# A change to a kernel

A Trainium2 kernel in raw Bass. Each change is traced through the code before it is run; then its result is given, and at the end why.

## The inputs

From the reference program:

~~~python
kernel_name = 'mk_decoder_postln_d1_seqx_r8_3b9038'
~~~

The reference program's inputs, by name, type and shape:

~~~text
x: float32 [4, 256, 256]
itok_BxS_13_99985: int32 [4, 256]
ctx_2048: float32 [4, 256, 256]
L0_attn_Wq: float32 [64, 256]
L0_attn_Wk: float32 [64, 256]
L0_attn_Wv: float32 [256, 256]
L0_attn_Wo: float32 [256, 256]
L0_ffn_Wr: float32 [256, 4]
L0_ffn_br: float32 [4]
L0_ffn_Wg: float32 [4, 256, 1024]
L0_ffn_Wu: float32 [4, 256, 1024]
L0_ffn_Wd: float32 [4, 1024, 256]
~~~

## The kernel

This version passes the check below. Parts that the changes do not touch are left out, as marked.

~~~python
from contextlib import ExitStack
import numpy as np
import concourse.bass as bass
from concourse import mybir
ALU = mybir.AluOpType
ACT = mybir.ActivationFunctionType
AX = mybir.AxisListType
F32 = mybir.dt.float32
F32R = mybir.dt.float32r
BF16 = mybir.dt.bfloat16
I32 = mybir.dt.int32
P = 128
D = 256
DK = D // P
BATCH, SEQ = 4, 256
TOKENS = BATCH * SEQ
CHUNKS = TOKENS // P
RANK = 64
E = 4
# ... lines 20 to 22 left out
NQ = 4
FQ = F // NQ
T = (TOKENS + E * (P - 1)) // P
EPS = 1e-5
FAR = float(1 << 20)
TOK, LOG, ROW = D, D + 1, 264
# ... lines 29 to 31 left out
RING = 6
PIECE = 512
GU = DK * 2 * FQ
# ... lines 35 to 42 stand in the diff
        def sb(name, shape, dt=F32):
            return ctx.enter_context(nc.sbuf_tensor(name, shape, dt))
        def sem(name):
            return ctx.enter_context(nc.semaphore(name))
        w_hi = sb("w_hi", [P, 2 * E * CHUNK], F32R)
        w_lo = sb("w_lo", [P, 2 * E * CHUNK], F32R)
        xr = sb("xr", [P, T * 2 * D], F32R)
        hT = sb("hT", [P, 2, 2, FQ], F32R)
        stage = sb("stage", [P, SLOTS, CHUNK])
        arena = sb("arena", [P, 9984])
        rows = sb("rows", [P, T, ROW])
# ... lines 54 to 60 stand in the diff
        ones = sb("ones", [P, P], BF16)
        ids = sb("ids", [P, CHUNKS], I32)
        wr = sb("wr", [P, DK, E])
        br = sb("br", [1, E])
        one_row = sb("one_row", [1, P])
        tok = sb("tok", [P, CHUNKS])
        tile_no = sb("tile_no", [P, T])
        fill = sb("fill", [P, E, CHUNKS])
        prio = sb("prio", [P, E])
        base2 = sb("base2", [P, E])
# ... lines 71 to 73 left out
        m1 = sb("m1", [P, CHUNKS, E], BF16)
        m1cum = sb("m1cum", [P, CHUNKS + 1, E], BF16)
        pos1 = sb("pos1", [P, CHUNKS, E])
        slot1f = sb("slot1f", [P, CHUNKS])
# ... lines 78 to 84 stand in the diff
        far = sb("far", [P, T])
        gt = sb("gt", [P, E, CHUNKS])
        ntile = sb("ntile", [P, E])
# ... lines 88 to 91 left out
        expert = sb("expert", [P, T])
        begun = sb("begun", [P, T])
        blk = sb("blk", [P, T])
        off1 = sb("off1", [P, T], I32)
# ... lines 96 to 101 left out
        stats = sb("stats", [P, 2, 6])
        mv = sb("mv", [P, 2, 2, 2])
        rstd = sb("rstd", [P, 2, 2])
        lmax = sb("lmax", [P, 1])
        lw = sb("lw", [P, E])
        lwmax = sb("lwmax", [P, 1])
# ... lines 108 to 119 left out
        woT = awt[:, 768:768 + DK * D].rearrange("p (k n) -> p k n", k=DK)
        wvo = carve(DK * D).rearrange("p (k n) -> p k n", k=DK)
        zt = carve(2 * 2 * D).rearrange("p (b c d) -> p b c d", b=2, c=2)
        at = carve(2 * 2 * SEQ).rearrange("p (b i j) -> p b i j", b=2, i=2)
# ... lines 124 to 131 stand in the diff
        def x2s(t, part):
            o = t * 2 * D + part * D
# ... lines 134 to 140 stand in the diff
            sem(n) for n in ("d_aqk", "d_avo", "d_xT0", "d_xT", "d_x", "d_ids", "d_wr"))
        d_init1, d_init2 = sem("d_init1"), sem("d_init2")
        d_chunk = [sem(f"d_chunk{i}") for i in range(SLOTS)]
        d_rows = [sem(f"d_rows{t}") for t in range(T)]
        d_scat = [sem(f"d_scat{i}") for i in range(RING)]
        consts = sem("consts")
        pad_ready = sem("pad_ready")
        wvo_done, wvo_copied = sem("wvo_done"), sem("wvo_copied")
        m1_ready, r1_done, route1 = sem("m1_ready"), sem("r1_done"), sem("route1")
        qk_done, z_done, s_done, t_done, o_done = (sem(n) for n in ("qk_done", "z_done", "s_done", "t_done", "o_done"))
        qk_copied, z_copied, exp_done, aT_copied = (sem(n) for n in ("qk_copied", "z_copied", "exp_done", "aT_copied"))
        negmax_ready, o_read = sem("negmax_ready"), sem("o_read")
        var_ready, rstd_ready, row_ready = sem("var_ready"), sem("rstd_ready"), sem("row_ready")
        split_hi, split_lo = sem("split_hi"), sem("split_lo")
        dve_step = sem("dve_step")
        x_done, xhi_done, xlo_done, g_done = (sem(n) for n in ("x_done", "xhi_done", "xlo_done", "g_done"))
# ... lines 157 to 164 stand in the diff
        LN1, LN2, LN3 = 0, BATCH, BATCH + T
        def scat(n):
            return d_scat[n % RING], 16 * (n // RING + 1)
# ... lines 168 to 172 left out
            return N_CTX + q * E + e
        def piece_list(n):
            got = []
# ... lines 176 to 183 stand in the diff
                    got.append((src, w_hi[:, o:o + PIECE], w_lo[:, o:o + PIECE]))
            return got
        all_pieces = [(n, i) + p for n in range(N_CTX + NQ * E) for i, p in enumerate(piece_list(n))]
# ... lines 187 to 193 left out
        items = [(q, t) for q in range(NQ) for t in range(T)]
        block = ctx.enter_context(nc.Block())
        @block.sync
        def _(sp):
            xT_rows = xT_in.rearrange("p (k n) -> p k n", k=DK)
            sp.dma_start(awt[:, 0:QKW], aw[:, 0:QKW]).then_inc(d_aqk, 16)
            sp.dma_start(xT[:, :, 0:SEQ], xT_rows[:, :, 0:SEQ]).then_inc(d_xT0, 16)
            sp.dma_start(awt[:, QKW:], aw[:, QKW:]).then_inc(d_avo, 16)
            sp.dma_start(xT[:, :, SEQ:], xT_rows[:, :, SEQ:]).then_inc(d_xT, 16)
            sp.wait_ge(pad_ready, 1)
            sp.dma_start(scr1.rearrange("(p r) c -> p r c", p=P),
                         padrow[:].unsqueeze(1).broadcast_to([P, T, ROW])).then_inc(d_init1, 16)
            sp.dma_start(xn, x_in.rearrange("p (c d) -> p c d", c=CHUNKS)).then_inc(d_x, 16)
            def load_chunk(n):
                if n >= SLOTS:
                    sp.wait_ge(split_lo, pieces_to(n - SLOTS + 1))
                src = ctx_in[:, n * CTX_CHUNK:(n + 1) * CTX_CHUNK] if n < N_CTX else wffn_in[n - N_CTX]
# ... lines 211 to 218 stand in the diff
            load_chunk(SLOTS + 1)
            for n in range(CHUNKS):
                sp.wait_ge(*scat(n))
            for t in range(T):
                sp.dma_start(rows[:, t, :], scr1[t * P:(t + 1) * P, :]).then_inc(d_rows[t], 16)
# ... lines 224 to 226 left out
            for n in range(CHUNKS, CHUNKS + T):
                sp.wait_ge(*scat(n))
            sp.wait_ge(tables, 2)
            for t in range(T):
                r = sp.value_load(row2[0:1, t:t + 1], min_val=0, max_val=(BLOCKS2 - 1) * P)
                sp.dma_start(rows[:, t, :], scr2[bass.ds(r, P), :]).then_inc(d_rows[t], 16)
            for n in range(N_CTX + 7, N_CTX + NQ * E):
                load_chunk(n)
            for n in range(CHUNKS + T, CHUNKS + 2 * T):
                sp.wait_ge(*scat(n))
        @block.gpsimd
        def _(pool):
            def const(ins):
                ins.then_inc(consts, 1)
                const.n += 1
            const.n = 0
            g = nc.gpsimd
            const(g.memset(padrow[:], 0.0))
            const(g.memset(ident[:], 1.0))
# ... lines 246 to 251 stand in the diff
            const(g.iota(tile_no[:], pattern=[[1, T]], base=0, channel_multiplier=0,
                         allow_small_or_imprecise_dtypes=True))
            const(g.iota(fill[:], pattern=[[0, E], [P, CHUNKS]], base=0, channel_multiplier=0,
# ... lines 255 to 259 left out
            pool.wait_ge(consts, const.n)
            g.memset(padrow[:, TOK:TOK + 1], FAR).then_inc(pad_ready, 1)
# ... lines 262 to 265 left out
            def split(k):
                _, _, src, hi, lo = all_pieces[k]
                pool.wait_ge(split_hi, k + 1)
                g.tensor_tensor(out=lo, in0=src, in1=hi.bitcast(F32), op=ALU.subtract).then_inc(split_lo, 1)
            def root(n, buf, width):
                pool.wait_ge(var_ready, n + 1)
                g.tensor_tensor(out=rstd[:, buf, 0:width], in0=mv[:, buf, 0:width, 1], in1=mhalf[:, 0:width],
                                op=ALU.pow).then_inc(rstd_ready, 1)
            pool.wait_ge(route1, 1)
            pool.wait_ge(d_init1, 16)
            done = 0
            for b in range(BATCH):
                root(LN1 + b, b % 2, 2)
                for i in range(2):
                    c = 2 * b + i
                    pool.wait_ge(row_ready, c + 1)
                    g.indirect_dma_start(out=scr1, out_offset=bass.IndirectOffsetOnAxis(ap=slot1[:, c:c + 1], axis=0),
                                         in_=ring[:, c % RING, :], in_offset=None, bounds_check=T * P - 1,
                                         oob_is_err=False).then_inc(d_scat[c % RING], 16)
# ... lines 285 to 297 stand in the diff
                if done < CTX_PIECES + Q_PIECES:
                    split(done)
                    done += 1
            assert done == CTX_PIECES + Q_PIECES
# ... lines 302 to 306 left out
            for t in range(T):
                n = CHUNKS + T + t
                root(LN3 + t, t % 2, 1)
                pool.wait_ge(out_ready, t + 1)
# ... lines 311 to 314 left out
        def _(pe):
            mm, tr = nc.tensor.matmul, nc.tensor.transpose
            def split_mm(dst, xhi, xlo, whi, wlo, start, stop):
                mm(dst, xhi, whi, start=start, stop=False)
                mm(dst, xhi, wlo, start=False, stop=False)
                return mm(dst, xlo, whi, start=False, stop=stop)
            def qk_of(b):
                if b >= 1:
                    pe.wait_ge(qk_copied, 2 * b)
                for k in range(DK):
                    last = mm(pQK[:, 0:SEQ], wqk[:, k, :], xT[:, k, b * SEQ:(b + 1) * SEQ],
                              start=k == 0, stop=k == DK - 1)
                last.then_inc(qk_done, 1)
# ... lines 328 to 330 left out
            pe.wait_ge(d_avo, 16)
            for d in range(DK):
                for k in range(DK):
# ... lines 334 to 345 stand in the diff
                pe.wait_ge(wvo_copied, 1)
                if b >= 1:
                    pe.wait_ge(z_copied, b)
                for i in range(2):
                    for k in range(DK):
                        o = b * SEQ + i * P
                        last = mm(pZ[:, i * D:(i + 1) * D], xT[:, k, o:o + P], wvo[:, k, :],
                                  start=k == 0, stop=k == DK - 1)
                last.then_inc(z_done, 1)
# ... lines 355 to 357 left out
                for i in range(2):
                    last = mm(pS[b % 2][:, i * SEQ:(i + 1) * SEQ], qk[:, b % 2, 0, i * P:(i + 1) * P],
                              qk[:, b % 2, 1, :], start=True, stop=True)
                last.then_inc(s_done, 1)
            def back(b):
# ... lines 363 to 365 left out
                for j in range(2):
                    for i in range(2):
                        last = tr(pT[:, j * SEQ + i * P:j * SEQ + (i + 1) * P],
                                  at[:, b % 2, i, j * P:(j + 1) * P], ident[:])
                last.then_inc(t_done, 1)
# ... lines 371 to 374 left out
                for i in range(2):
                    for j in range(2):
                        last = mm(pO[:, i * D:(i + 1) * D], aT[:, b % 2, j, i * P:(i + 1) * P],
                                  zt[:, b % 2, j, :], start=j == 0, stop=j == 1)
                last.then_inc(o_done, 1)
            front(0)
            pe.wait_ge(d_xT, 16)
            for b in range(BATCH):
# ... lines 383 to 391 stand in the diff
                if t >= 1:
                    pe.wait_ge(xlo_done, t)
                for k in range(DK):
                    last = tr(pX[:, k * P:(k + 1) * P], rows[:, t, k * P:(k + 1) * P], ident[:])
                last.then_inc(x_done, 1)
            def up(t):
                pe.wait_ge(xlo_done, t + 1)
                if t >= 1:
# ... lines 400 to 407 stand in the diff
                pe.wait_ge(h_done, t + 1)
                if t >= 1:
                    pe.wait_ge(hlo_done, t)
                for k in range(DK):
                    last = tr(pH[:, k * P:(k + 1) * P], hid[:, t % 2, k * P:(k + 1) * P], ident[:])
                last.then_inc(ht_done, 1)
            def down(t):
                pe.wait_ge(hlo_done, t + 1)
                if t >= 1:
# ... lines 417 to 440 stand in the diff
                    pe.wait_ge(slot_ready, t)
# ... lines 442 to 457 stand in the diff
                    pe.wait_ge(xlo_done, T + t - 1)
                for k in range(DK):
                    last = tr(fX[t % 2][:, k * P:(k + 1) * P], rows[:, t, k * P:(k + 1) * P], ident[:])
                last.then_inc(x_done, 1)
# ... lines 462 to 465 left out
            def fup(j):
# ... lines 467 to 473 left out
                off = w_off(j)
                for k in range(DK):
                    w = bass.ds(off + ((q % 2) * E * CHUNK + k * 2 * FQ), 2 * FQ)
                    last = split_mm(fA[j % 2][:, :], x2s(t, 0)[:, k * P:(k + 1) * P], x2s(t, 1)[:, k * P:(k + 1) * P],
                                    w_hi[:, w], w_lo[:, w], k == 0, k == DK - 1)
                last.then_inc(g_done, 1)
            def fth(j):
# ... lines 481 to 483 left out
                for k in range(FQ // P):
                    last = tr(fH[j % 2][:, k * P:(k + 1) * P], hid[:, (T + j) % 2, k * P:(k + 1) * P], ident[:])
                last.then_inc(ht_done, 1)
            def fdown(j):
# ... lines 488 to 492 left out
                off = offs.pop(j)
                for k in range(FQ // P):
                    w = bass.ds(off + ((q % 2) * E * CHUNK + GU + k * D), D)
                    last = split_mm(fY[j % 2][:, 0:D], hT[:, b, 0, k * P:(k + 1) * P], hT[:, b, 1, k * P:(k + 1) * P],
# ... lines 497 to 508 left out
                if i >= 2:
                    fdown(i - 2)
        @block.scalar
# ... lines 512 to 517 stand in the diff
                    act.wait_ge(s_done, b - 1)
                for w in range(2):
                    a(qk[:, b % 2, w, :], pQK[w * RANK:(w + 1) * RANK, 0:SEQ], ACT.Copy).then_inc(qk_copied, 1)
# ... lines 521 to 523 left out
                a(zt[:, b % 2, :, :].rearrange("p c d -> p (c d)"), pZ[:, :], ACT.Copy).then_inc(z_copied, 1)
# ... lines 525 to 531 left out
            def split(k):
                n, _, src, hi, _ = all_pieces[k]
                act.wait_ge(d_chunk[n % SLOTS], 16 * (n // SLOTS + 1))
                if n >= chunk_of(2, 0):
                    act.wait_ge(y_done, T + ((n - N_CTX) // E - 1) * T)
                a(hi, src, ACT.Copy).then_inc(split_hi, 1)
            front(0)
            exps(0)
            done = 0
            for b in range(BATCH):
                if b + 1 < BATCH:
                    front(b + 1)
                    exps(b + 1)
                act.wait_ge(t_done, b + 1)
# ... lines 546 to 551 stand in the diff
                act.wait_ge(x_done, t + 1)
                if t >= 2:
                    act.wait_ge(g_done, t - 1)
                a(x1T(t, 0), pX[:, 0:D], ACT.Copy).then_inc(xhi_done, 1)
            def silu(t):
# ... lines 557 to 576 stand in the diff
                    split(done)
                    done += 1
            def fxhi(t):
                act.wait_ge(x_done, T + t + 1)
                if t == 0:
                    act.wait_ge(y_done, T)
                a(x2s(t, 0), fX[t % 2][:, 0:D], ACT.Copy).then_inc(xhi_done, 1)
            def fsilu(j):
                act.wait_ge(g_done, T + j + 1)
                act.wait_ge(h_done, T + j - 1)
                a(gate[:, (T + j) % 2, :], fA[j % 2][:, 0:FQ], ACT.Silu).then_inc(silu_done, 1)
            def fhhi(j):
                act.wait_ge(ht_done, T + j + 1)
                act.wait_ge(y_done, T + j - 1)
# ... lines 591 to 603 stand in the diff
                        for k in quarter_pieces(q + 1, t):
                            split(k)
                if i == T:
                    a(lexp[:], rows[:, :, LOG:LOG + E], ACT.Exp).then_inc(lexp_done, 1)
        @block.vector
        def _(dve):
            v = nc.vector
            steps = [0]
            def step(ins):
# ... lines 613 to 619 stand in the diff
                for e in range(1, E):
                    step(v.tensor_tensor(out=first[:, e:e + 1], in0=first[:, e - 1:e], in1=ntile[:, e - 1:e], op=ALU.add))
                step(v.tensor_tensor(out=past[:], in0=tile_no[:].unsqueeze(2).broadcast_to([P, T, E]),
                                     in1=first[:].unsqueeze(1).broadcast_to([P, T, E]), op=ALU.is_ge))
# ... lines 624 to 630 stand in the diff
            step(v.tensor_copy(idf[:], ids[:]))
            for e in range(1, E):
                step(v.tensor_scalar(out=ge1[:, e, :], in0=idf[:], scalar1=float(e * PER_EXPERT), scalar2=None,
                                     op0=ALU.is_ge))
            step(v.tensor_tensor(out=m1[:].rearrange("p c e -> p e c"), in0=ge1[:, 0:E, :], in1=ge1[:, 1:E + 1, :],
                                 op=ALU.subtract))
            for c in range(CHUNKS):
                v.tensor_tensor(out=m1cum[:, c + 1, :], in0=m1cum[:, c, :], in1=m1[:, c, :],
                                op=ALU.add).then_inc(m1_ready, 1)
# ... lines 640 to 649 stand in the diff
                                 in1=first128[:].unsqueeze(1).broadcast_to([P, CHUNKS, E]), op=ALU.add))
# ... lines 651 to 656 stand in the diff
                v.tensor_scalar(out=negmax[:, b % 2, :], in0=negmax[:, b % 2, :], scalar1=-1.0, scalar2=None,
                                op0=ALU.mult).then_inc(negmax_ready, 1)
            def norm(n, buf, i, row, done):
                dve.wait_ge(rstd_ready, n + 1)
                v.tensor_scalar(out=row, in0=row, scalar1=mv[:, buf, i, 0:1], scalar2=rstd[:, buf, i:i + 1],
                                op0=ALU.subtract, op1=ALU.mult).then_inc(done, 1)
            def moments(buf, width, rowsof):
                for i in range(width):
                    step(v.bn_stats(stats[:, i, :], rowsof[i]))
                for i in range(width):
                    step(v.bn_aggr(mv[:, buf, i, :], stats[:, i, :]))
                v.tensor_scalar(out=mv[:, buf, 0:width, 1], in0=mv[:, buf, 0:width, 1], scalar1=EPS, scalar2=None,
                                op0=ALU.add).then_inc(var_ready, 1)
            maxes(0)
            dve.wait_ge(d_x, 16)
            for b in range(BATCH):
# ... lines 673 to 676 left out
                for i in range(2):
                    c = 2 * b + i
                    if c >= RING:
                        dve.wait_ge(*scat(c - RING))
                    v.tensor_copy(ring[:, c % RING, TOK:TOK + 1], tok[:, c:c + 1])
                    v.memset(ring[:, c % RING, LOG:ROW], 0.0)
                    v.scalar_tensor_tensor(out=ring[:, c % RING, 0:D], in0=pO[:, i * D:(i + 1) * D],
                                           scalar=rinv[:, b % 2, i:i + 1], in1=xn[:, c, :],
                                           op0=ALU.mult, op1=ALU.add).then_inc(o_read, 1)
                dve.wait_ge(o_read, 2 * (b + 1))
# ... lines 687 to 692 stand in the diff
                dve.wait_ge(xhi_done, t + 1)
                if t >= 2:
                    dve.wait_ge(g_done, t - 1)
                v.tensor_tensor(out=x1T(t, 1), in0=pX[:, 0:D], in1=x1T(t, 0).bitcast(F32),
                                op=ALU.subtract).then_inc(xlo_done, 1)
            def hidden(t):
# ... lines 699 to 755 stand in the diff
            step(v.tensor_tensor(out=begun[:], in0=tile_no[:], in1=begun[:], op=ALU.subtract))
            step(v.scalar_tensor_tensor(out=blk[:], in0=expert[:], scalar=float(REGION // P), in1=begun[:],
                                        op0=ALU.mult, op1=ALU.add))
            v.tensor_scalar(out=row2[:], in0=blk[:], scalar1=float(P), scalar2=None, op0=ALU.mult).then_inc(tables, 1)
            def fxlo(t):
                dve.wait_ge(xhi_done, T + t + 1)
                v.tensor_tensor(out=x2s(t, 1), in0=fX[t % 2][:, 0:D], in1=x2s(t, 0).bitcast(F32),
                                op=ALU.subtract).then_inc(xlo_done, 1)
            def fhidden(j):
                dve.wait_ge(silu_done, T + j + 1)
                dve.wait_ge(ht_done, T + j - 1)
                v.tensor_tensor(out=hid[:, (T + j) % 2, :], in0=fA[j % 2][:, FQ:2 * FQ], in1=gate[:, (T + j) % 2, :],
                                op=ALU.mult).then_inc(h_done, 1)
# ... lines 769 to 789 left out
            def finish(t):
                n = CHUNKS + T + t
                dve.wait_ge(*scat(n - RING))
                dve.wait_ge(y_done, T + len(items) - T + t + 1)
                r = ring[:, n % RING, 0:D]
                v.scalar_tensor_tensor(out=r, in0=fY[(len(items) - T + t) % 2][:, 0:D], scalar=topw[:, t:t + 1],
                                       in1=acc[:, t, :], op0=ALU.mult, op1=ALU.add).then_inc(y_read, 1)
# ... lines 797 to 803 stand in the diff
                if i + 2 < T:
                    fxlo(i + 2)
                if i < len(items):
# ... lines 807 to 817 left out
def kernel(**inputs):
    import concourse.bacc as bacc
    from concourse.bass_utils import run_bass_kernel_spmd
    def rows_first(a, k):
        n = a.shape[-1]
        return np.ascontiguousarray(a.reshape(k, P, n).transpose(1, 0, 2).reshape(P, k * n))
# ... lines 824 to 826 left out
    ctx = np.asarray(inputs["ctx_2048"])
    wg, wu, wd = (np.asarray(inputs[f"L0_ffn_W{c}"]) for c in "gud")
    aw = np.concatenate([rows_first(np.concatenate([wq, wk], 0).T, DK), rows_first(wv, DK), rows_first(wo.T, DK)], 1)
# ... lines 830 to 836 left out
    arrays = {
        "in_attn_w": np.ascontiguousarray(aw),
        "in_xT": rows_first(x.T, DK),
        "in_x_tok": rows_first(x, CHUNKS),
        "in_ids": np.ascontiguousarray(np.asarray(inputs["itok_BxS_13_99985"]).reshape(CHUNKS, P).T),
# ... lines 842 to 847 stand in the diff
    args = [nc.dram_tensor(n, a.shape, mybir.dt.from_np(a.dtype), kind="ExternalInput").ap() for n, a in arrays.items()]
    out = nc.dram_tensor("out_tokens", (TOKENS, D), F32, kind="ExternalOutput").ap()
    route_kernel(nc, *args, out)
    got = run_bass_kernel_spmd(nc, [arrays], core_ids=[0]).results[0]["out_tokens"]
    return got.reshape(BATCH, SEQ, D)
~~~

## The check

Each version is built for the chip and then run in the instruction-level simulator with its race detector on. The run must end, and the outputs must be finite and agree with the reference within bounds. A version can fail by a data race, a semaphore race, a deadlock, NaN or inf, wrong values, a read of memory that it has not written, or a refusal by the build. The simulator fills memory that was never written with NaN and refuses most reads of bytes that still belong to an earlier tile.

## Change 1, to the kernel above

~~~diff
--- before.py
+++ after.py
@@ -35,8 +35,9 @@
 CHUNK = GU + (FQ // P) * D
 SLOTS = 3
 CTX_CHUNK = (E // 2) * DK * D
+CW = E + D + E
 N_CTX = 2
-def route_kernel(nc, aw, xT_in, x_in, ids_in, wr_in, br_in, ctx_in, wffn_in, out):
+def route_kernel(nc, aw, xT_in, x_in, ids_in, wr_in, br_in, ctx_in, ctxn_in, wffn_in, out):
     scr1 = nc.dram_tensor("x1_sorted", (T * P, ROW), F32).ap()
     scr2 = nc.dram_tensor("x2_sorted", (BLOCKS2 * P, ROW), F32).ap()
     with ExitStack() as ctx:
@@ -54,7 +55,14 @@
         ring = sb("ring", [P, RING, ROW])
         gate = sb("gate", [P, 2, FQ])
         hid = sb("hid", [P, 2, FQ])
-        x2T = sb("x2T", [P, D])
+        ones_f = sb("ones_f", [P, P])
+        wrc = sb("wrc", [P, DK, E])
+        br_all = sb("br_all", [P, E])
+        x1logit = sb("x1logit", [P, 2, E])
+        rawlogit = sb("rawlogit", [P, 2, E])
+        logit = sb("logit", [P, E])
+        nmr = sb("nmr", [P, 2])
+        fill2 = sb("fill2", [P, E, CHUNKS])
         padrow = sb("padrow", [P, ROW])
         ident = sb("ident", [P, P])
         below = sb("below", [P, P], BF16)
@@ -78,7 +86,7 @@
         slot1 = sb("slot1", [P, CHUNKS], I32)
         m2 = sb("m2", [P, T, E], BF16)
         m2cum = sb("m2cum", [P, T + 1, E], BF16)
-        pos2 = sb("pos2", [P, 2, E])
+        pos2 = sb("pos2", [P, E])
         slot2f = sb("slot2f", [P, T])
         slot2 = sb("slot2", [P, T], I32)
         valid = sb("valid", [P, T])
@@ -124,8 +132,10 @@
         aT = carve(2 * 2 * SEQ).rearrange("p (b j i) -> p b j i", b=2, j=2)
         qk = carve(2 * 2 * SEQ).rearrange("p (b w i) -> p b w i", b=2, w=2)[0:RANK]
         acc = arena[:, 0:T * D].rearrange("p (t d) -> p t d", t=T)
-        ctx_hi, ctx_lo = xr[:, 0:E * DK * D], xr[:, E * DK * D:2 * E * DK * D]
-        X1T = 2 * E * DK * D
+        X1T = 2 * E * DK * CW
+        ctx_hi, ctx_lo = xr[:, 0:X1T // 2], xr[:, X1T // 2:X1T]
+        ctx_hi4, ctx_lo4 = (c.rearrange("p (e k n) -> p e k n", e=E, k=DK) for c in (ctx_hi, ctx_lo))
+        ctxn = w_hi[:, E * CHUNK:E * CHUNK + E * DK * D].bitcast(F32).rearrange("p (e k f) -> p e k f", e=E, k=DK)
         def x1T(t, part):
             o = X1T + (t % 2) * 2 * D + part * D
             return xr[:, o:o + D]
@@ -134,7 +144,8 @@
             return xr[:, o:o + D]
         bank = [ctx.enter_context(nc.psum_tensor(f"bank{i}", [P, 512], F32)) for i in range(8)]
         pQK, pZ, pS, pT, pO, pR1, pW = bank[0], bank[1], bank[2:4], bank[4], bank[5], bank[6], bank[7]
-        pX, pG, pH, pY, pC, pL, pR = bank[0], bank[1], bank[2], bank[3], bank[4], bank[5], bank[6]
+        pX, pG, pH, pY, pL, pR = bank[0], bank[1], bank[2], bank[3], bank[5], bank[6]
+        pWrSum, pBr, pM = pO[:, 0:E], pO[:, 8:8 + E], pR1[:, 160:160 + E * DK * E]
         fX = [bank[0], bank[7]]
         fA, fH, fY = [bank[1], bank[5]], [bank[2], bank[6]], [bank[3], bank[4]]
         d_aqk, d_avo, d_xT0, d_xT, d_x, d_ids, d_wr = (
@@ -157,8 +168,11 @@
         silu_done, h_done, ht_done, hhi_done, hlo_done = (
             sem(n) for n in ("silu_done", "h_done", "ht_done", "hhi_done", "hlo_done"))
         y_done, y_read = sem("y_done"), sem("y_read")
-        x2_ready, c_done, c_copied = sem("x2_ready"), sem("c_done"), sem("c_copied")
-        l_done, mask_ready, r_done, slot_ready = (sem(n) for n in ("l_done", "mask_ready", "r_done", "slot_ready"))
+        d_ctxn = sem("d_ctxn")
+        br_done, wrc_ready, m_done, router_hi, router_lo = (
+            sem(n) for n in ("br_done", "wrc_ready", "m_done", "router_hi", "router_lo"))
+        x2_ready, nmr_ready = sem("x2_ready"), sem("nmr_ready")
+        mask_ready, r_done, slot_ready = (sem(n) for n in ("mask_ready", "r_done", "slot_ready"))
         n_done, tables = sem("n_done"), sem("tables")
         lexp_done, topw_ready = sem("lexp_done"), sem("topw_ready")
         out_ready = sem("out_ready")
@@ -176,8 +190,9 @@
             for i in range(pieces(n)):
                 src = stage[:, n % SLOTS, i * PIECE:(i + 1) * PIECE]
                 if n < N_CTX:
-                    o = n * CTX_CHUNK + i * PIECE
-                    got.append((src, ctx_hi[:, o:o + PIECE], ctx_lo[:, o:o + PIECE]))
+                    e = n * (E // 2) + i
+                    got.append((src.rearrange("p (k d) -> p k d", k=DK), ctx_hi4[:, e, :, E:E + D],
+                                ctx_lo4[:, e, :, E:E + D]))
                 else:
                     q, e = divmod(n - N_CTX, E)
                     o = ((q % 2) * E + e) * CHUNK + i * PIECE
@@ -211,8 +226,7 @@
                 sp.dma_start(stage[:, n % SLOTS, 0:pieces(n) * PIECE], src).then_inc(d_chunk[n % SLOTS], 16)
             for n in range(SLOTS):
                 load_chunk(n)
-            sp.dma_start(wr[:], wr_in.rearrange("p (k n) -> p k n", k=DK)).then_inc(d_wr, 16)
-            sp.dma_start(br[:], br_in).then_inc(d_wr, 16)
+            sp.dma_start(ctxn, ctxn_in.rearrange("p (e k f) -> p e k f", e=E, k=DK)).then_inc(d_ctxn, 16)
             sp.dma_start(scr2.rearrange("(p r) c -> p r c", p=P),
                          padrow[:].unsqueeze(1).broadcast_to([P, BLOCKS2, ROW])).then_inc(d_init2, 16)
             load_chunk(SLOTS)
@@ -246,6 +260,7 @@
             const(g.memset(below[:], 1.0))
             const(g.memset(ones[:], 1.0))
             const(g.memset(one_row[:], 1.0))
+            const(g.memset(ones_f[:], 1.0))
             const(g.memset(mhalf[:], -0.5))
             const(g.iota(tok[:], pattern=[[P, CHUNKS]], base=0, channel_multiplier=1,
                          allow_small_or_imprecise_dtypes=True))
@@ -285,13 +300,14 @@
                 split(done)
                 done += 1
             pool.wait_ge(d_init2, 16)
-            for i in range(T + 4):
+            for i in range(T + 3):
                 if 1 <= i <= T:
                     root(LN2 + i - 1, (i - 1) % 2, 1)
-                if 4 <= i:
-                    t = i - 4
+                if 3 <= i:
+                    t = i - 3
                     n = CHUNKS + t
                     pool.wait_ge(slot_ready, t + 1)
+                    pool.wait_ge(x2_ready, t + 1)
                     g.indirect_dma_start(out=scr2, out_offset=bass.IndirectOffsetOnAxis(ap=slot2[:, t:t + 1], axis=0),
                                          in_=ring[:, n % RING, :], in_offset=None, bounds_check=E * REGION - 1,
                                          oob_is_err=False).then_inc(d_scat[n % RING], 16)
@@ -334,12 +350,26 @@
                     last = mm(pW[:, d * D:(d + 1) * D], wv[:, k, d * P:(d + 1) * P], woT[:, k, :],
                               start=k == 0, stop=k == DK - 1)
             last.then_inc(wvo_done, 1)
-            pe.wait_ge(consts, 13)
+            pe.wait_ge(consts, 14)
             pe.wait_ge(m1_ready, CHUNKS)
             R1 = pR1[:, 0:CHUNKS * E]
             mm(R1, below[:], m1[:].rearrange("p c e -> p (c e)"), start=True, stop=False)
             mm(R1, ones[:], m1cum[:, 0:CHUNKS, :].rearrange("p c e -> p (c e)"), start=False, stop=True)
             mm(pR1[:, 64:64 + E], ones[:], m1cum[:, CHUNKS, :], start=True, stop=True).then_inc(r1_done, 1)
+            pe.wait_ge(d_wr, 32)
+            for k in range(DK):
+                mm(pWrSum, ones_f[:], wr[:, k, :], start=k == 0, stop=k == DK - 1)
+            mm(pBr, one_row[:], br[:], start=True, stop=True).then_inc(br_done, 1)
+            def ctx_router():
+                pe.wait_ge(d_ctxn, 16)
+                pe.wait_ge(wrc_ready, 1)
+                for e in range(E):
+                    for f in range(DK):
+                        o = (e * DK + f) * E
+                        for k in range(DK):
+                            last = mm(pM[:, o:o + E], ctxn[:, e, k, f * P:(f + 1) * P], wrc[:, k, :],
+                                      start=k == 0, stop=k == DK - 1)
+                last.then_inc(m_done, 1)
             def front(b):
                 if b >= 1:
                     qk_of(b)
@@ -383,9 +413,11 @@
                 if b + 1 < BATCH:
                     front(b + 1)
                 back(b)
+                if b == 1:
+                    ctx_router()
             offs = {}
             def ctx_off(t):
-                offs[t] = pe.value_load(off1[0:1, t:t + 1], min_val=0, max_val=(E - 1) * DK * D)
+                offs[t] = pe.value_load(off1[0:1, t:t + 1], min_val=0, max_val=(E - 1) * DK * CW)
                 return offs[t]
             def tx(t):
                 pe.wait_ge(d_rows[t], 16)
@@ -400,8 +432,8 @@
                     pe.wait_ge(h_done, t)
                 off = ctx_off(t)
                 for k in range(DK):
-                    w = bass.ds(off + k * D, D)
-                    last = split_mm(pG[:, 0:D], x1T(t, 0)[:, k * P:(k + 1) * P], x1T(t, 1)[:, k * P:(k + 1) * P],
+                    w = bass.ds(off + k * CW, E + D)
+                    last = split_mm(pG[:, 0:E + D], x1T(t, 0)[:, k * P:(k + 1) * P], x1T(t, 1)[:, k * P:(k + 1) * P],
                                     ctx_hi[:, w], ctx_lo[:, w], k == 0, k == DK - 1)
                 last.then_inc(g_done, 1)
             def th(t):
@@ -417,24 +449,10 @@
                     pe.wait_ge(y_read, t)
                 off = offs.pop(t)
                 for k in range(DK):
-                    w = bass.ds(off + k * D, D)
-                    last = split_mm(pY[:, 0:D], hT[:, t % 2, 0, k * P:(k + 1) * P], hT[:, t % 2, 1, k * P:(k + 1) * P],
+                    w = bass.ds(off + (k * CW + E), D + E)
+                    last = split_mm(pY[:, 0:D + E], hT[:, t % 2, 0, k * P:(k + 1) * P], hT[:, t % 2, 1, k * P:(k + 1) * P],
                                     ctx_hi[:, w], ctx_lo[:, w], k == 0, k == DK - 1)
                 last.then_inc(y_done, 1)
-            def tc(t):
-                pe.wait_ge(x2_ready, t + 1)
-                if t >= 1:
-                    pe.wait_ge(c_copied, t)
-                for k in range(DK):
-                    last = tr(pC[:, k * P:(k + 1) * P], ring[:, (CHUNKS + t) % RING, k * P:(k + 1) * P], ident[:])
-                last.then_inc(c_done, 1)
-            def logits(t):
-                pe.wait_ge(c_copied, t + 1)
-                if t >= 1:
-                    pe.wait_ge(mask_ready, t)
-                for k in range(DK):
-                    mm(pL[:, 0:E], x2T[:, k * P:(k + 1) * P], wr[:, k, :], start=k == 0, stop=False)
-                mm(pL[:, 0:E], one_row[:], br[:], start=False, stop=True).then_inc(l_done, 1)
             def rank(t):
                 pe.wait_ge(mask_ready, t + 1)
                 if t >= 1:
@@ -442,16 +460,14 @@
                 mm(pR[:, 0:E], below[:], m2[:, t, :], start=True, stop=False)
                 mm(pR[:, 0:E], ones[:], m2cum[:, t, :], start=False, stop=True).then_inc(r_done, 1)
             pe.wait_ge(split_lo, CTX_PIECES)
+            pe.wait_ge(router_lo, 2)
             pe.wait_ge(tables, 1)
-            pe.wait_ge(d_wr, 32)
             tx(0)
-            for i in range(T + 4):
-                for stage_of, t in ((tx, i + 1), (up, i), (down, i - 1), (logits, i - 3), (rank, i - 4),
-                                    (tc, i - 2), (th, i)):
+            for i in range(T + 2):
+                for stage_of, t in ((tx, i + 1), (up, i), (down, i - 1), (th, i), (rank, i - 2)):
                     if 0 <= t < T and not (stage_of is tx and t == 0):
                         stage_of(t)
-            pe.wait_ge(slot_ready, T)
-            mm(pR[:, 0:E], ones[:], m2cum[:, T, :], start=True, stop=True).then_inc(n_done, 1)
+            mm(pL[:, 0:E], ones[:], m2cum[:, T, :], start=True, stop=True).then_inc(n_done, 1)
             def ftx(t):
                 pe.wait_ge(d_rows[t], 32)
                 if t >= 2:
@@ -512,6 +528,8 @@
         def _(act):
             a = nc.scalar.activation
             act.dma_start(ids[:], ids_in).then_inc(d_ids, 16)
+            act.dma_start(wr[:], wr_in.rearrange("p (k n) -> p k n", k=DK)).then_inc(d_wr, 16)
+            act.dma_start(br[:], br_in).then_inc(d_wr, 16)
             def front(b):
                 act.wait_ge(qk_done, b + 1)
                 if b >= 2:
@@ -546,6 +564,14 @@
                 if b >= 2:
                     act.wait_ge(o_done, b - 1)
                 a(aT[:, b % 2, :, :].rearrange("p j i -> p (j i)"), pT[:, :], ACT.Copy).then_inc(aT_copied, 1)
+                if b == 2:
+                    act.wait_ge(wrc_ready, 1)
+                    for e in range(E):
+                        last = a(ctx_hi4[:, e, :, 0:E], wrc[:], ACT.Copy)
+                    last.then_inc(router_hi, 1)
+                    act.wait_ge(m_done, 1)
+                    a(ctx_hi4[:, :, :, E + D:CW], pM.rearrange("p (e k n) -> p e k n", e=E, k=DK),
+                      ACT.Copy).then_inc(router_hi, 1)
                 split(done)
                 done += 1
             def xhi(t):
@@ -557,20 +583,20 @@
                 act.wait_ge(g_done, t + 1)
                 if t >= 2:
                     act.wait_ge(h_done, t - 1)
-                a(gate[:, t % 2, :], pG[:, 0:D], ACT.Silu).then_inc(silu_done, 1)
-            def evac(t):
-                act.wait_ge(c_done, t + 1)
-                if t >= 1:
-                    act.wait_ge(l_done, t)
-                a(x2T[:], pC[:, 0:D], ACT.Copy).then_inc(c_copied, 1)
+                a(gate[:, t % 2, :], pG[:, E:E + D], ACT.Silu).then_inc(silu_done, 1)
             def hhi(t):
                 act.wait_ge(ht_done, t + 1)
                 if t >= 2:
                     act.wait_ge(y_done, t - 1)
                 a(hT[:, t % 2, 0, :], pH[:, 0:D], ACT.Copy).then_inc(hhi_done, 1)
+            def norm_row(n, buf, row, done):
+                act.wait_ge(nmr_ready, n + 1)
+                a(row, row, ACT.Identity, bias=nmr[:, buf:buf + 1], scale=rstd[:, buf, 0:1]).then_inc(done, 1)
+            def norm2(t):
+                norm_row(t, t % 2, ring[:, (CHUNKS + t) % RING, 0:D], x2_ready)
             xhi(0)
             for i in range(T + 2):
-                for stage_of, t in ((xhi, i + 1), (silu, i), (evac, i - 2), (hhi, i)):
+                for stage_of, t in ((xhi, i + 1), (silu, i), (norm2, i - 2), (hhi, i)):
                     if 0 <= t < T and not (stage_of is xhi and t == 0):
                         stage_of(t)
                 if done < CTX_PIECES + Q_PIECES:
@@ -591,13 +617,16 @@
                 a(hT[:, (T + j) % 2, 0, :], fH[j % 2][:, 0:FQ], ACT.Copy).then_inc(hhi_done, 1)
             fxhi(0)
             fxhi(1)
-            for i in range(len(items) + 1):
+            for i in range(len(items) + 3):
                 if i + 2 < T:
                     fxhi(i + 2)
                 if i < len(items):
                     fsilu(i)
-                if i >= 1:
+                if 1 <= i <= len(items):
                     fhhi(i - 1)
+                t = i - 3 - (len(items) - T)
+                if t >= 0:
+                    norm_row(T + t, t % 2, ring[:, (CHUNKS + T + t) % RING, 0:D], out_ready)
                 if i < len(items):
                     q, t = items[i]
                     if q + 1 < NQ:
@@ -613,7 +642,13 @@
                 steps[0] += 1
                 ins.then_inc(dve_step, 1)
                 dve.wait_ge(dve_step, steps[0])
-            def tile_tables(count_bank, col):
+            def mark(ins):
+                steps[0] += 1
+                ins.then_inc(dve_step, 1)
+                return steps[0]
+            def after(n):
+                dve.wait_ge(dve_step, n)
+            def tile_tables(count_bank, col, fill):
                 step(v.tensor_tensor(out=gt[:], in0=count_bank[:, col:col + E].unsqueeze(2).broadcast_to([P, E, CHUNKS]),
                                      in1=fill[:], op=ALU.is_gt))
                 step(v.tensor_reduce(out=ntile[:], in_=gt[:], axis=AX.X, op=ALU.add))
@@ -624,7 +659,6 @@
                 step(v.tensor_reduce(out=expert[:], in_=past[:, :, 1:E], axis=AX.X, op=ALU.add))
             step(v.memset(first[:], 0.0))
             step(v.memset(m1cum[:], 0.0))
-            step(v.memset(m2cum[:], 0.0))
             step(v.memset(ge1[:], 0.0))
             step(v.memset(ge1[:, 0, :], 1.0))
             dve.wait_ge(d_ids, 16)
@@ -640,10 +674,10 @@
                 dve.wait_ge(m1_ready, c + 1)
             dve.wait_ge(wvo_done, 1)
             v.tensor_copy(wvo.rearrange("p k n -> p (k n)"), pW[:, :]).then_inc(wvo_copied, 1)
-            dve.wait_ge(consts, 13)
+            dve.wait_ge(consts, 14)
             dve.wait_ge(r1_done, 1)
-            tile_tables(pR1, 64)
-            v.tensor_scalar(out=off1[:], in0=expert[:], scalar1=float(DK * D), scalar2=None,
+            tile_tables(pR1, 64, fill)
+            v.tensor_scalar(out=off1[:], in0=expert[:], scalar1=float(DK * CW), scalar2=None,
                             op0=ALU.mult).then_inc(tables, 1)
             step(v.tensor_scalar(out=first128[:], in0=first[:], scalar1=float(P), scalar2=None, op0=ALU.mult))
             step(v.tensor_tensor(out=pos1[:], in0=pR1[:, 0:CHUNKS * E].rearrange("p (c e) -> p c e", e=E),
@@ -651,6 +685,13 @@
             step(v.tensor_tensor(out=pos1[:], in0=pos1[:], in1=m1[:], op=ALU.mult))
             step(v.tensor_reduce(out=slot1f[:], in_=pos1[:], axis=AX.X, op=ALU.add))
             v.tensor_copy(slot1[:], slot1f[:]).then_inc(route1, 1)
+            v.tensor_scalar(out=m2cum[:, 0, :], in0=base2[:], scalar1=1.0 / P, scalar2=None, op0=ALU.mult)
+            v.tensor_tensor(out=fill2[:], in0=fill[:], in1=base2[:].unsqueeze(2).broadcast_to([P, E, CHUNKS]),
+                            op=ALU.add)
+            dve.wait_ge(br_done, 1)
+            v.scalar_tensor_tensor(out=wrc[:], in0=pWrSum.unsqueeze(1).broadcast_to([P, DK, E]), scalar=-1.0 / D,
+                                   in1=wr[:], op0=ALU.mult, op1=ALU.add).then_inc(wrc_ready, 1)
+            v.tensor_copy(br_all[:], pBr)
             def maxes(b):
                 dve.wait_ge(s_done, b + 1)
                 step(v.reduce_max(negmax[:, b % 2, :], pS[b % 2][:, :].rearrange("p (i j) -> p i j", i=2), AX.X))
@@ -687,6 +728,13 @@
                 moments(b % 2, 2, [ring[:, (2 * b + i) % RING, 0:D] for i in range(2)])
                 for i in range(2):
                     norm(LN1 + b, b % 2, i, ring[:, (2 * b + i) % RING, 0:D], row_ready)
+                if b == 2:
+                    dve.wait_ge(router_hi, 2)
+                    v.tensor_tensor(out=ctx_lo4[:, :, :, 0:E], in0=wrc[:].unsqueeze(1).broadcast_to([P, E, DK, E]),
+                                    in1=ctx_hi4[:, :, :, 0:E].bitcast(F32), op=ALU.subtract).then_inc(router_lo, 1)
+                    v.tensor_tensor(out=ctx_lo4[:, :, :, E + D:CW], in0=pM.rearrange("p (e k n) -> p e k n", e=E, k=DK),
+                                    in1=ctx_hi4[:, :, :, E + D:CW].bitcast(F32),
+                                    op=ALU.subtract).then_inc(router_lo, 1)
             def ring_of(t):
                 return (CHUNKS + t) % RING
             def xlo(t):
@@ -699,57 +747,95 @@
                 dve.wait_ge(silu_done, t + 1)
                 if t >= 2:
                     dve.wait_ge(ht_done, t - 1)
-                v.tensor_tensor(out=hid[:, t % 2, :], in0=pG[:, 0:D], in1=gate[:, t % 2, :],
+                v.tensor_copy(x1logit[:, t % 2, :], pG[:, 0:E])
+                v.tensor_tensor(out=hid[:, t % 2, :], in0=pG[:, E:E + D], in1=gate[:, t % 2, :],
                                 op=ALU.mult).then_inc(h_done, 1)
             def hlo(t):
                 dve.wait_ge(hhi_done, t + 1)
                 v.tensor_tensor(out=hT[:, t % 2, 1, :], in0=pH[:, 0:D], in1=hT[:, t % 2, 0, :].bitcast(F32),
                                 op=ALU.subtract).then_inc(hlo_done, 1)
-            def resid(t):
-                dve.wait_ge(y_done, t + 1)
-                dve.wait_ge(*scat(CHUNKS + t - RING))
-                r = ring[:, ring_of(t), 0:D]
-                ins = v.tensor_tensor(out=r, in0=pY[:, 0:D], in1=rows[:, t, 0:D], op=ALU.add)
-                ins.then_inc(y_read, 1)
-                dve.wait_ge(y_read, t + 1)
-                v.tensor_copy(ring[:, ring_of(t), TOK:TOK + 1], rows[:, t, TOK:TOK + 1])
-                moments(t % 2, 1, [r])
-            def norm2(t):
-                norm(LN2 + t, t % 2, 0, ring[:, ring_of(t), 0:D], x2_ready)
             def validity():
                 for t in range(T):
                     dve.wait_ge(d_rows[t], 16)
                 step(v.tensor_scalar(out=valid[:], in0=rows[:, :, TOK], scalar1=float(TOKENS), scalar2=None,
                                      op0=ALU.is_lt))
                 step(v.tensor_scalar(out=far[:], in0=valid[:], scalar1=-FAR, scalar2=FAR, op0=ALU.mult, op1=ALU.add))
-            def mask(t):
-                dve.wait_ge(l_done, t + 1)
-                step(v.reduce_max(lmax[:], pL[:, 0:E], AX.X))
-                lm = ring[:, ring_of(t), LOG:LOG + E]
-                step(v.tensor_scalar(out=lm, in0=pL[:, 0:E], scalar1=lmax[:], scalar2=None, op0=ALU.subtract))
-                step(v.scalar_tensor_tensor(out=lw[:], in0=lm, scalar=0.0, in1=prio[:], op0=ALU.is_ge, op1=ALU.mult))
-                step(v.reduce_max(lwmax[:], lw[:], AX.X))
-                step(v.tensor_scalar(out=m2[:, t, :], in0=lw[:], scalar1=lwmax[:], scalar2=valid[:, t:t + 1],
-                                     op0=ALU.is_equal, op1=ALU.mult))
-                v.tensor_tensor(out=m2cum[:, t + 1, :], in0=m2cum[:, t, :], in1=m2[:, t, :],
-                                op=ALU.add).then_inc(mask_ready, 1)
-            def slot(t):
-                dve.wait_ge(r_done, t + 1)
-                step(v.tensor_tensor(out=pos2[:, 0, :], in0=pR[:, 0:E], in1=base2[:], op=ALU.add))
-                step(v.tensor_tensor(out=pos2[:, 1, :], in0=pos2[:, 0, :], in1=m2[:, t, :], op=ALU.mult))
-                step(v.reduce_sum(slot2f[:, t:t + 1], pos2[:, 1, :], AX.X))
-                v.tensor_scalar(out=slot2[:, t:t + 1], in0=slot2f[:, t:t + 1], scalar1=far[:, t:t + 1], scalar2=None,
-                                op0=ALU.add).then_inc(slot_ready, 1)
+            def in_phase2(t):
+                return 0 <= t < T
             xlo(0)
-            for i in range(T + 4):
-                if i == 3:
+            for i in range(T + 3):
+                r, m, s = i - 1, i - 2, i - 3
+                if i == 2:
                     validity()
-                for stage_of, t in ((xlo, i + 1), (hidden, i), (resid, i - 1), (hlo, i), (norm2, i - 1),
-                                    (mask, i - 3), (slot, i - 4)):
-                    if 0 <= t < T and not (stage_of is xlo and t == 0):
-                        stage_of(t)
+                if in_phase2(m):
+                    dve.wait_ge(rstd_ready, LN2 + m + 1)
+                    dve.wait_ge(y_read, m + 1)
+                    v.scalar_tensor_tensor(out=nmr[:, m % 2:m % 2 + 1], in0=mv[:, m % 2, 0, 0:1], scalar=-1.0,
+                                           in1=rstd[:, m % 2, 0:1], op0=ALU.mult, op1=ALU.mult).then_inc(nmr_ready, 1)
+                    m_logit = mark(v.scalar_tensor_tensor(out=logit[:], in0=rawlogit[:, m % 2, :],
+                                                          scalar=rstd[:, m % 2, 0:1], in1=br_all[:],
+                                                          op0=ALU.mult, op1=ALU.add))
+                if in_phase2(s):
+                    dve.wait_ge(r_done, s + 1)
+                    s_own = mark(v.tensor_tensor(out=pos2[:], in0=pR[:, 0:E], in1=m2[:, s, :], op=ALU.mult))
+                if in_phase2(i + 1):
+                    xlo(i + 1)
+                if in_phase2(m):
+                    after(m_logit)
+                    m_max = mark(v.reduce_max(lmax[:], logit[:], AX.X))
+                if in_phase2(s):
+                    after(s_own)
+                    s_sum = mark(v.reduce_sum(slot2f[:, s:s + 1], pos2[:], AX.X))
+                if in_phase2(i):
+                    hidden(i)
+                lm = ring[:, ring_of(m), LOG:LOG + E]
+                if in_phase2(m):
+                    after(m_max)
+                    m_rel = mark(v.tensor_scalar(out=lm, in0=logit[:], scalar1=lmax[:], scalar2=None,
+                                                 op0=ALU.subtract))
+                if in_phase2(s):
+                    after(s_sum)
+                    v.tensor_scalar(out=slot2[:, s:s + 1], in0=slot2f[:, s:s + 1], scalar1=far[:, s:s + 1],
+                                    scalar2=None, op0=ALU.add).then_inc(slot_ready, 1)
+                row = ring[:, ring_of(r), 0:D]
+                if in_phase2(r):
+                    dve.wait_ge(y_done, r + 1)
+                    dve.wait_ge(h_done, r + 1)
+                    dve.wait_ge(*scat(CHUNKS + r - RING))
+                    v.tensor_tensor(out=rawlogit[:, r % 2, :], in0=pY[:, D:D + E], in1=x1logit[:, r % 2, :], op=ALU.add)
+                    v.tensor_tensor(out=row, in0=pY[:, 0:D], in1=rows[:, r, 0:D], op=ALU.add).then_inc(y_read, 1)
+                if in_phase2(m):
+                    after(m_rel)
+                    m_prio = mark(v.scalar_tensor_tensor(out=lw[:], in0=lm, scalar=0.0, in1=prio[:],
+                                                         op0=ALU.is_ge, op1=ALU.mult))
+                if in_phase2(r):
+                    v.tensor_copy(ring[:, ring_of(r), TOK:TOK + 1], rows[:, r, TOK:TOK + 1])
+                    dve.wait_ge(y_read, r + 1)
+                    r_stats = mark(v.bn_stats(stats[:, 0, :], row))
+                if in_phase2(m):
+                    after(m_prio)
+                    m_top = mark(v.reduce_max(lwmax[:], lw[:], AX.X))
+                if in_phase2(r):
+                    after(r_stats)
+                    r_mv = mark(v.bn_aggr(mv[:, r % 2, 0, :], stats[:, 0, :]))
+                if in_phase2(m):
+                    after(m_top)
+                    m_one = mark(v.tensor_scalar(out=m2[:, m, :], in0=lw[:], scalar1=lwmax[:],
+                                                 scalar2=valid[:, m:m + 1], op0=ALU.is_equal, op1=ALU.mult))
+                if in_phase2(r):
+                    after(r_mv)
+                    v.tensor_scalar(out=mv[:, r % 2, 0:1, 1], in0=mv[:, r % 2, 0:1, 1], scalar1=EPS, scalar2=None,
+                                    op0=ALU.add).then_inc(var_ready, 1)
+                if in_phase2(m):
+                    after(m_one)
+                    if m >= 1:
+                        dve.wait_ge(mask_ready, m)
+                    v.tensor_tensor(out=m2cum[:, m + 1, :], in0=m2cum[:, m, :], in1=m2[:, m, :],
+                                    op=ALU.add).then_inc(mask_ready, 1)
+                if in_phase2(i):
+                    hlo(i)
             dve.wait_ge(n_done, 1)
-            tile_tables(pR, 0)
+            tile_tables(pL, 0, fill2)
             step(v.tensor_scalar(out=off2[:], in0=expert[:], scalar1=float(CHUNK), scalar2=None, op0=ALU.mult))
             step(v.tensor_tensor(out=pastf[:], in0=past[:], in1=first[:].unsqueeze(1).broadcast_to([P, T, E]), op=ALU.mult))
             step(v.reduce_max(begun[:], pastf[:], AX.X))
@@ -797,7 +883,11 @@
                 dve.wait_ge(y_read, len(items) + t + 1)
                 moments(t % 2, 1, [r])
             def finish_norm(t):
-                norm(LN3 + t, t % 2, 0, ring[:, (CHUNKS + T + t) % RING, 0:D], out_ready)
+                dve.wait_ge(rstd_ready, LN3 + t + 1)
+                if t >= 2:
+                    dve.wait_ge(out_ready, t - 1)
+                v.scalar_tensor_tensor(out=nmr[:, t % 2:t % 2 + 1], in0=mv[:, t % 2, 0, 0:1], scalar=-1.0,
+                                       in1=rstd[:, t % 2, 0:1], op0=ALU.mult, op1=ALU.mult).then_inc(nmr_ready, 1)
             fxlo(0)
             fxlo(1)
             for i in range(len(items) + 3):
@@ -842,6 +932,7 @@
         "in_wr": rows_first(np.asarray(inputs["L0_ffn_Wr"]), DK),
         "in_br": np.ascontiguousarray(np.asarray(inputs["L0_ffn_br"]).reshape(1, E)),
         "in_ctxT": np.ascontiguousarray(ctxT),
+        "in_ctx": np.concatenate([rows_first(ctx[e], DK) for e in range(E)], 1),
         "in_w_ffn": np.ascontiguousarray(np.stack(chunks)),
     }
     nc = bacc.Bacc("TRN2", target_bir_lowering=False, num_devices=1)
~~~

### Trace

1. Hunks in order.
 - CW=264 and a new `ctxn_in` argument.
 - `x2T` replaced by `ones_f`, `wrc`, `br_all`, `x1logit`, `rawlogit`, `logit`, `nmr`, `fill2`. `pos2` shrinks.
 - `X1T` and the ctx layout in `xr` widen. `ctxn` aliases `w_hi`. `pWrSum`/`pBr` sit in bank 5, `pM` in bank 6, and `pC` goes.
 - Semaphores swapped; `piece_list` targets `ctx_hi4`.
 - SP loads `ctxn`; ACT now loads wr and br.
 - Pool gains a const, loops T+3, and waits `x2_ready`.
 - PE: consts 14, column sums, `ctx_router`, wider up/down, `tc`/`logits` gone, count into `pL`.
 - ACT: router copies, `norm2` and the final norm.
 - DVE: `mark`/`after`, base in `m2cum`, `fill2`, the interleaved phase-2 loop, `nmr`.
 - Host adds `in_ctx`.

2. Sizes. T=(1024+508)//128=11, so `xr` has 5632 columns. X1T=2·4·2·264=4224 and `x1T` ends at 4224+1024=5248, inside. The new tiles total 776 bytes per partition against 1024 freed by `x2T`, plus a smaller `pos2`, so space does not grow.

3. Does `ctxn` collide with FFN weights? `pH[:, 0:D]` fills a FQ-wide `hT`, so FQ=256 and CHUNK=1024+512=1536. `ctxn` covers `w_hi` columns 6144..8191. Quarter 0 occupies 0..6143; quarter 1 is written only by `quarter_pieces(q + 1, t)` in the FFN loop, after ACT passed `act.wait_ge(m_done, 1)`. The fp32 bytes are gone from use before the f32r data arrives. A builder rule about f32r matmul sources written earlier under an F32 view remains possible; the Trainium skill does not say.

4. Algebra. `pWrSum` sums wr over both k, and wrc = wr − sum/D, so x@wrc equals (x−mean)@wr. The down result's extra columns must give hid@(W@wrc). `pM` at (e·2+f)·4 contracts `ctxn[:, e, k, f*P:..]`, rows n of ctx[e], with wrc. With W the transposed ctx[e] (`in_ctxT`) that is W@wrc for row block f, matching index k of `ctx_hi4`. Up reads off+k·264, 260 wide: [wrc|W]. Down reads from +4: [W|M]. The largest end is 3·528+264+4+260=2112, exactly `ctx_hi`. `off1` now scales by DK*CW. The lines building `ctxT` are left out.

5. Constants. `consts` goes from 13 to 14 for exactly one new `const(...)`. `one_row`, `ones_f` and `base2` are all read behind those waits. `d_wr` has two DMAs and its reader waits for the full 32, so no partial count can pass.

6. Bank 5 early. DVE reads `pWrSum` and `pBr` after `br_done`. The later PE write to `pO` in back(0) follows the transposes, which need exps, which need `negmax_ready` from DVE after `br_all`. The PE-side waits at 363-365 and 371-374 are left out, yet the dataflow names in front of them lead there. VectorE is strict FIFO, so the copy without an increment is finished by then.

7. Bank 6. PE writes `pM` after `wrc_ready`, which follows DVE's last `pR1` read. The groups run one after another, so each `start` clearing bits in the bank hurts none. ACT reads after `m_done`, DVE after `router_hi` 2, PE's rank after `router_lo` 2. No two engines meet there.

8. Deadlock at b=2? ACT finishes aT(2), then needs `m_done`; PE runs `ctx_router` at b==1, before back(2). It needs `d_ctxn`, queued on SP before load_chunk(3), and `wrc_ready`, issued before maxes(0). DVE's `router_hi` wait follows its norms for b=2 and ACT needs none of DVE's later work. This one opens no cycle.

9. Phase 2, middle trip i=5 on DVE: r=4, m=3, s=2. nmr and logit need rstd_ready for 3: Pool root(3) at its trip 4. `r_done` 3 needs PE rank(2) at PE trip 4, which needs mask 2, made at DVE trip 4. hidden(5) needs silu(5), which ACT issues before norm2(3). y_done 5 is down(4) at PE trip 5, before rank(3) there. hlo(5) needs hhi(5), after norm2(3), whose nmr came first. First trips: i=0 only xlo/hidden/hlo; i=2 runs `validity()` before `valid` is read for m=0. Last, i=13: s=10 only, PE having ranked 10 at trip 12.

10. Can Pool overwrite rstd[t%2] while ACT norm2(t-2) reads it? Pool has waited only for x2_ready of t-3. But root(t) waits var_ready of t, set at DVE trip t+1, after hlo(t) waited `hhi_done` t+1; ACT issues hhi(t) after norm2(t-2). The same chain protects `nmr`: DVE writes nmr for m at trip m+2, past hlo(m). Closed by `dve.wait_ge(hhi_done, t + 1)`.

11. Same-engine reads after writes: the chains use `after(m_logit)`, `after(m_max)`, `after(m_rel)`, `after(m_prio)`, `after(m_top)`, `after(m_one)`, likewise s and r. `x1logit` is covered by `h_done` r+1, `rawlogit` by `y_read` m+1, m2cum by `mask_ready` m. `dve_step` is incremented by one in-order engine, so a value names one instruction. Buffers of two parities are reused two trips later.

12. Ring. r waits scat(CHUNKS+r−6); for r=6 that is scatter 8, Pool trip 3. The scatter waits both `slot_ready` and `x2_ready`, so row, TOK and logits are in place. Columns 261..263 were zeroed in phase 1.

13. Slots: m2cum[0]=base2/128 summed over 128 ones gives base2, small multiples in bf16. The count also carries base, met by `fill2`. m2cum[0] and every later entry are written, so the dropped memset leaves no hole. Invalid rows have zero m2 and get FAR.

14. `pL` count: `slot_ready` T no longer guards it, but it uses bank 5, not `pR`, and rank(10) waited mask 11. Does fup(1), on bank 5, overtake `tile_tables(pL...)`? ftx waits `d_rows[t]` 32, loaded by SP only after `tables` 2, past those reads.

15. Split counts: 4 in the batches, 12 remain; ACT has 13 trips and Pool 14, so the assert holds.

16. Final norm: ACT t=i−3−(len−T) runs to T−1 at i=len+2. `nmr_ready` T+t+1 continues from 11. DVE waits `out_ready` t−1 before reusing nmr, and Pool's wait on out_ready t+1 guards rstd. Lines 807-817 are left out; DVE's loop ends at len+2, so finish_norm(t) can come no later than ACT needs.

17. Operands: `router_lo` has three free dimensions, within the 3-D tensor_tensor form; one PSUM input each; activation takes [P,1] bias and scale.

18. No fault was found. The riskiest new access is ACT's read of rstd against Pool's next root, closed by the `hhi_done` wait. Residual doubts are the f32r alias of `w_hi` and a close routing tie. The forecast is that the version should pass.

Verdict before the run: it passes the check (chance of passing: 82 in 100).

### Result

The version passed the check.

## Why change 1 passed

A near version failed with a data race:

~~~text
PsumBankConflict: PSUM bank conflict (core 0): DVE READ(bank6) and the earlier PE WRITE(bank6) both use PSUM bank 6, partitions 0-31, and nothing orders them: the earlier instruction is PE instruction #11 and engine DVE is only synchronized with PE instructions through #9.
Prior Instruction I-616 :  PE Matmult out=[dt.float32@bank6_set+128:[[512, 128], [1, 4]]] in=[dt.float32@wr_set+4:[[8, 128], [1, 4]], dt.float32@ones_f_set:[[128, 128], [1, 128]]] start_tensor_calc=False stop_tensor_calc=True tile_size=(128, 128) tile_position=(0, 0) 
[cut]
~~~

From that version to this one:

~~~diff
--- before.py
+++ after.py
@@ -146,5 +146,5 @@
         pQK, pZ, pS, pT, pO, pR1, pW = bank[0], bank[1], bank[2:4], bank[4], bank[5], bank[6], bank[7]
         pX, pG, pH, pY, pL, pR = bank[0], bank[1], bank[2], bank[3], bank[5], bank[6]
-        pWrSum, pBr, pM = pR1[:, 128:128 + E], pR1[:, 136:136 + E], pR1[:, 160:160 + E * DK * E]
+        pWrSum, pBr, pM = pO[:, 0:E], pO[:, 8:8 + E], pR1[:, 160:160 + E * DK * E]
         fX = [bank[0], bank[7]]
         fA, fH, fY = [bank[1], bank[5]], [bank[2], bank[6]], [bank[3], bank[4]]
~~~

The easiest place to break is the new PE work issued straight after the matmul that carries `r1_done`: the column sums into `pWrSum` and the bias into `pBr`. DVE waits for PE only up to `r1_done` and then reads bank 6 through `tile_tables(pR1, 64, fill)` and the first `pos1` line. PE waits only for `d_wr` before these matmuls, so they can run during those reads.

The line that keeps this right is `pWrSum, pBr, pM = pO[:, 0:E], pO[:, 8:8 + E], ...`, which puts them in bank 5, where no printed earlier access lies. DVE reads them after `br_done`.

The near version had `pWrSum` at `pR1[:, 128:128 + E]`. Its message names I-616, PE instruction #11, writing `bank6_set+128` from `wr_set+4` and `ones_f_set`: the k=1 sum. DVE was synchronized with PE only through #9, likely the `r1_done` matmul. The DVE reader is cut off; likely it is the `gt` line of `tile_tables`.

Disjoint columns do not help: the Trainium skill's PSUM page says a different address in the same bank and quadrant still collides. The message applies the same rule.

`pM` stays in bank 6 safely: `ctx_router` waits for `wrc_ready`, which DVE increments after its last `pR1` read.

On a chip. No chip run of this version is shown, and a pass in the simulator leaves that open.

The trace in hindsight. The forecast was right. Step 7 decided the bank 6 part: `pM` is written only after `wrc_ready`, behind the `pR1` reads. Step 6 checked bank 5 after the DVE reads but did not say that moving the sums off bank 6 is what frees them from `tile_tables`.

Step 17's "one PSUM input each" is inexact: the first `router_lo` instruction reads only SBUF (`wrc` and `ctx_hi4`). No new VectorE instruction has more than one PSUM input, so its conclusion stands. The recounts hold: 776 bytes, X1T 4224, end 5248, largest weight end 2112, 13 ACT and 14 Pool trips.

Steps 6 and 16 rested partly on left-out lines, step 13 on the unprinted `base2`, and step 15 on the unprinted piece counts. The pass settles, for build and simulator, the doubts over the `w_hi` alias and the routing tie.

To carry over. When a change adds PE matmuls right after one that signals another engine, check whether they write the bank which that engine is about to read. Unused columns of the same bank give no protection; a different bank or a wait on the reader does.
